# A change to a kernel

A Trainium2 kernel in raw Bass. Each change is traced through the code before it is run; then its result is given, and at the end why.

## The inputs

From the reference program:

~~~python
kernel_name = 'mk_recurrent_d2_jaxref_r8_a1a90c'
~~~

The reference program's inputs, by name, type and shape:

~~~text
L0_attn_x: float32 [4, 1024, 128]
L0_attn_g1: float32 [128]
L0_attn_b1: float32 [128]
L0_attn_Wqkv_a: float32 [128, 384]
L0_attn_bqkv_a: float32 [384]
L0_attn_Wp_a: float32 [128, 128]
L0_attn_bp_a: float32 [128]
L0_attn_Wqkv_s: float32 [128, 384]
L0_attn_bqkv_s: float32 [384]
L0_attn_Wo_s: float32 [128, 128]
L0_attn_bo_s: float32 [128]
L0_attn_Wo: float32 [128, 128]
L0_attn_bo: float32 [128]
L0_attn_gm: float32 [128]
L0_attn_bm: float32 [128]
L0_attn_W1: float32 [128, 512]
L0_attn_b1m: float32 [512]
L0_attn_W2: float32 [512, 128]
L0_attn_b2m: float32 [128]
L0_ffn_W_fc: float32 [512, 128]
L0_ffn_ln_w: float32 [512]
L0_ffn_ln_b: float32 [512]
L0_ffn_W_proj: float32 [128, 512]
L1_attn_wq: float32 [1024, 128]
L1_attn_wk: float32 [1024, 128]
L1_attn_wv: float32 [1024, 128]
L1_attn_wo: float32 [128, 1024]
L1_ffn_w_gate: float32 [352, 128]
L1_ffn_w_up: float32 [352, 128]
L1_ffn_w_down: float32 [128, 352]
~~~

## The kernel

This version passes the check below. Parts that the changes do not touch are left out, as marked.

~~~python
from contextlib import ExitStack
import numpy as np
import concourse.bass as bass
from concourse import mybir
F32 = mybir.dt.float32
BF16 = mybir.dt.bfloat16
I32 = mybir.dt.int32
ALU = mybir.AluOpType
ACT = mybir.ActivationFunctionType
X = mybir.AxisListType.X
NB, L, C = 4, 1024, 128
P = 128
# ... lines 13 to 18 stand in the diff
QB = 16
WIN_SCALE = float(np.float32(1) / np.sqrt(np.float32(E0)))
# ... lines 21 to 28 stand in the diff
    0, 1, 2, 3, 4, 5, 6, 7, 8, 9, 10, 14, 18)
V_N = 22
R_BV, R_BO, R_B2 = 0, 256, 384
R_N = 512
JOBS = (
    [("xaT", "a", 0), ("ks", "a", 1), ("qa", "a", 2), ("ka", "v", 3), ("qs", "a", 1), ("xnT", "v", 0),
     ("v0", "v", 2), ("v1", "v", 3), ("ktok", "a", 0), ("kv", "v", 1),
# ... lines 36 to 48 left out
    def __init__(self, sem, per_seq, before=0):
        self.sem, self.per_seq, self.before = sem, per_seq, before
# ... lines 51 to 70 left out
def place_uses():
# ... lines 72 to 77 left out
    before = []
    last = [u - NU for u in last]
    for u, n in enumerate(size):
        at = first_bank[u]
        before.append(max(last[at:at + n]))
        last[at:at + n] = [u] * n
    return first_bank, before
USE_BANK, USE_BEFORE = place_uses()
V_STEPS = 108
def program(nc, x, head_w, wtab, vtab, rtab, ctab, w_gate, w_up, w_down, out):
    with ExitStack() as ctx:
        def sb(name, shape, dt=F32):
            return ctx.enter_context(nc.sbuf_tensor(name, shape, dt))
        def sem(name):
            return ctx.enter_context(nc.semaphore(name))
        def sig(name, per_seq, before=0):
            return Signal(sem(name), per_seq, before)
        cst = sb("cst", [P, C_N])
        wts = sb("wts", [P, W_N])
# ... lines 97 to 109 stand in the diff
        bsum = sb("bsum", [P, 1])
        ones = sb("ones", [P, P])
# ... lines 112 to 123 left out
        tmp = sb("tmp", [P, T, C])
        st = sb("st", [P, 8, T])
# ... lines 126 to 135 stand in the diff
        NQ = T * FI
        work = sb("work", [P, 4 * NQ])
        kaT, qf, kf, z0, z1, z2, z3, interT, ktok_, state_ = (work[:, k * L:(k + 1) * L] for k in range(10))
        ktok, state = (w.rearrange("p (t c) -> p t c", t=T) for w in (ktok_, state_))
        qa_, qz_, qy_, qs_ = (work[:, k * NQ:(k + 1) * NQ] for k in range(4))
        val = sb("val", [P, T, 2 * C])
        rdenT = sb("rdenT", [P, L])
        winT = sb("winT", [P, L])
        linT = sb("linT", [P, L])
        sumT = sb("sumT", [P, L])
        x1 = sb("x1", [P, T, C])
        s0 = sb("s0", [P, T, C])
        gate = sb("gate", [P, T, C])
        ost = sb("ost", [P, T, C])
        probs = sb("probs", [P, 12 * 512])
        quarter = [probs[:, k * 512:(k + 1) * 512].rearrange("p (j r) -> p j r", j=GH) for k in range(12)]
        pr, ptc, ptp, am, ext = quarter[0:3] + quarter[11:12], quarter[3:5], quarter[5:7], quarter[7:10], quarter[10]
        h_sq = quarter[0:7] + quarter[11:12]
        nmx = sb("nmx", [P, 4, GH])
        den = sb("den", [P, 4, GH])
        rdn = sb("rdn", [P, 4, GH])
        red = sb("red", [P, P])
        poke = sb("poke", [P, 3])
        red2 = sb("red2", [P, P])
        hw = sb("hw", [E1, 4, C])
        G = sb("G", [P, P])
        Bv = sb("Bv", [P, P])
        yT = winT
        Z = linT[:, :].rearrange("p (t c) -> p t c", t=T)
        pb = [probs[:, k * L:(k + 1) * L] for k in range(4)]
        pt = quarter[8:8 + NPT]
# ... lines 167 to 172 stand in the diff
        sg = sb("sg", [P, 2, FI])
        hqT = big0[:, 0:3 * L].rearrange("p (k r) -> p k r", k=3)
        pair = [ctx.enter_context(nc.psum_tensor(f"pair{i}", [P, 2, 512], F32)) for i in range(4)]
# ... lines 176 to 181 left out
        def jtiles(name):
            return tiles(JOBS[JOB[name]][2])
        def bank(n):
            return pair[n // 2][:, n % 2, :]
        def used(name):
            n = USE_BANK[USE[name]]
            return bank(n) if name in range(4) else flat(n // 2)
        loaded = sem("loaded")
        x_in = sig("x_in", 16)
        hw_in = sem("hw_in")
        stored = sig("stored", 16, 16)
        pool_const = sem("pool_const")
        filled = sig("filled", len(JOBS))
        by_v = sig("drained_by_vector", sum(e == "v" for _, e, _ in JOBS))
        by_a = sig("drained_by_scalar", sum(e == "a" for _, e, _ in JOBS))
        v_own = sem("v_own")
        stat_in = sig("stat_in", 5)
        rstd_out = sig("rstd_out", 5)
# ... lines 200 to 206 stand in the diff
        win_exp = sig("win_exp", 32)
        win_rden = sig("win_rden", 32)
# ... lines 209 to 214 stand in the diff
        lin_am = sig("lin_am", 32)
        lin_pv = sig("lin_pv", 32)
        lin_out = sig("lin_out", T)
        fc_full = sig("fc_filled", T)
        fc_gelu = sig("fc_gelu", T)
        hid_mean = sig("hid_mean", 1)
        hid_sq = sig("hid_squares", 1)
        hid_norm = sig("hid_norm", T)
        up_done = sig("up_silu", T)
# ... lines 224 to 237 left out
        set_v = sem("setup_v")
# ... lines 239 to 241 left out
        def drained(eng, b, name):
            k = JOB[name]
            eng.wait_ge(*(by_v if JOBS[k][1] == "v" else by_a)(b, drained_count(k)))
        @block.sync
        def _(sp):
            sp.sem_inc(stored.sem, 16)
            sp.dma_start(cst[:, :], ctab).then_inc(loaded, 16)
# ... lines 249 to 275 left out
        def _(pool):
# ... lines 277 to 288 left out
            with pool.Fori(0, NB) as b:
                steps = [0]
                def step(ins):
                    steps[0] += 1
                    ins.then_inc(p_own.sem, 1)
# ... lines 294 to 305 stand in the diff
                first_norms(b + 1)
                b3 = lambda ap: ap.rearrange("p (n q) -> p n q", q=QB)
                scale = lambda k: qsc[:, k, :].unsqueeze(2).broadcast_to([P, NQ // QB, QB])
# ... lines 309 to 316 left out
                link(pool.tensor_tensor(b3(qa_), b3(qa_), scale(1), ALU.mult))
# ... lines 318 to 320 left out
                for k in range(len(midpoints)):
                    pool.wait_ge(*p_own(b, steps[0]))
                    step(pool.tensor_tensor(qy_, qy_, z[k % 2], ALU.add))
# ... lines 324 to 329 left out
        def _(act):
            act.wait_ge(loaded, 16 * 9)
            for dst, src in ((ident_b, C_ID), (causal_b, C_CAUS)):
                act.activation(dst[:, :], cst[:, src:src + P], ACT.Copy).then_inc(set_a, 1)
            for k in range(2):
# ... lines 335 to 341 stand in the diff
                    act.wait_ge(*filled(b, JOB[name] + 1))
                full("xaT")
                act.activation(xaT[:, :], jflat("xaT"), ACT.Identity, bias=vec[:, V_B1:V_B1 + 1],
                               scale=vec[:, V_G1:V_G1 + 1]).then_inc(by_a.sem, 1)
                def features(job, neg_part, pos_part, bias, minus_bias, scale):
                    full(job)
                    act.activation(neg_part[:, :], jflat(job), ACT.Relu, bias=minus_bias, scale=-scale)\
                       .then_inc(feat_neg.sem, 1)
                    act.activation(pos_part[:, :], jflat(job), ACT.Relu, bias=bias, scale=scale).then_inc(by_a.sem, 1)
                    act.wait_ge(*feat_neg(b, 1 if job == "ks" else 2))
                    act.activation(neg_part[:, :], neg_part[:, :], ACT.Exp, scale=-1.0).then_inc(feat_exp.sem, 1)
                features("ks", z2, z3, vec[:, V_BKS:V_BKS + 1], bks_neg[:, 0:1], 1.0)
                full("qa")
                for j in range(GH):
                    ins = act.activation(qam[:, :, j, :], jtiles("qa"), ACT.Identity, bias=bqa_m[:, j:j + 1],
                                         scale=hmask_s[:, j:j + 1])
                ins.then_inc(by_a.sem, 1)
# ... lines 359 to 365 stand in the diff
                    S = pair[s % 2][:, :, :].rearrange("p a n -> p (a n)").rearrange("p (j k) -> p j k", j=GH)
                    for j in range(GH):
# ... lines 368 to 373 stand in the diff
                    act.wait_ge(*fc_full(b, t + 1))
                    act.activation(hid[:, t, :], bank(4 + t % 2), ACT.Gelu, accum_out=hst[:, 0, t:t + 1])\
                       .then_inc(fc_gelu.sem, 1)
                act.wait_ge(*hid_mean(b, 1))
                for t in range(T):
                    ins = act.activation(h_sq[t].rearrange("p j r -> p (j r)"), hid[:, t, :], ACT.Square, bias=hst[:, 1, t:t + 1],
                                         accum_out=hst[:, 2, t:t + 1])
                ins.then_inc(hid_sq.sem, 1)
                def drain_fT(f):
                    full(f"fT_{f}")
                    act.activation(hidT[:, f, :], jflat(f"fT_{f}"), ACT.Identity,
                                   bias=vec[:, V_LNB + f:V_LNB + f + 1],
                                   scale=vec[:, V_LNW + f:V_LNW + f + 1]).then_inc(by_a.sem, 1)
                full("sumT")
                act.activation(sumT[:, :], jflat("sumT"), ACT.Identity, bias=bsum[:, 0:1]).then_inc(by_a.sem, 1)
# ... lines 389 to 391 left out
                act.activation(gate[:, :, :], jtiles("ffn"), ACT.Silu).then_inc(by_a.sem, 1)
                full("hT")
                act.activation(xaT[:, :], jflat("hT"), ACT.Identity, bias=vec[:, V_BM:V_BM + 1],
                               scale=vec[:, V_GM:V_GM + 1]).then_inc(by_a.sem, 1)
                for f in range(FB):
                    full(f"w1_{f}")
                    act.activation(h1T[:, f, :], jflat(f"w1_{f}"), ACT.Gelu,
                                   bias=vec[:, V_B1M + f:V_B1M + f + 1]).then_inc(by_a.sem, 1)
# ... lines 400 to 412 left out
                def l1_head(i, first):
                    for u, use in enumerate(USES):
                        if use == "Y":
                            act.wait_ge(u_full, i * NU + u + 1)
                            act.activation(yT[:, :], used("Y"), ACT.Copy, scale=L1_SCALE).then_inc(u_free, 1)
# ... lines 418 to 425 left out
                        else:
                            k, w = ORDER.index(use), (use + 1) * P
                            act.wait_ge(l_max, i * T + k + 1)
                            act.activation(pb[k % 4][:, 0:w], used(use)[:, 0:w], ACT.Exp,
                                           bias=nm1[:, use:use + 1], accum_out=dn1[:, use:use + 1])\
# ... lines 431 to 434 left out
                for k in range(3):
                    n = min(P, FI - k * P)
                    full(f"hqT_{k}")
                    act.activation(hqT[0:n, k, :], jflat(f"hqT_{k}")[0:n, :], ACT.Copy).then_inc(by_a.sem, 1)
                full("down")
                act.activation(gate[:, :, :], jtiles("down"), ACT.Silu).then_inc(by_a.sem, 1)
        @block.vector
        def _(dve):
            own = [0]
            def bc(ap, n):
                return ap.unsqueeze(2).broadcast_to([P, ap.shape[1], n])
            def bcm(ap, n):
                return ap.unsqueeze(1).broadcast_to([P, n, ap.shape[1]])
# ... lines 448 to 474 left out
            for k, w in enumerate((W_FC, W_PROJ)):
                dve.tensor_reduce(rsum[:, k:k + 1], wts[:, w:w + FF], X, ALU.add, apply_absolute_value=True)\
                   .then_inc(set_v, 1)
            dve.wait_ge(set_pe, 1)
            slink(dve.tensor_scalar(half[:, 0:2], bank(0)[:, 0:2], 1.0 / (FF * C), 1e-6, ALU.mult, ALU.add))
            slink(dve.tensor_scalar(half[:, 2:4], half[:, 0:2], -0.5, None, ALU.mult))
            slink(dve.tensor_scalar(half[:, 0:2], half[:, 0:2], 0.5, None, ALU.mult))
            for k, w in enumerate((W_FC, W_PROJ)):
                m = wts[:, w:w + FF]
                slink(dve.tensor_scalar(qa_[:, 0:FF], m, half[:, 2 + k:3 + k], None, ALU.is_lt))
# ... lines 485 to 491 stand in the diff
            dve.tensor_scalar(bqs_neg[:, :], vec[:, V_BQS:V_BQS + 1], -WIN_SCALE, None, ALU.mult).then_inc(set_v, 1)
            dve.tensor_scalar(bks_neg[:, :], vec[:, V_BKS:V_BKS + 1], -1.0, None, ALU.mult).then_inc(set_v, 1)
            dve.tensor_tensor(bsum[:, :], vec[:, V_BPA:V_BPA + 1], vec[:, V_BOS:V_BOS + 1], ALU.add).then_inc(set_v, 1)
            dve.wait_ge(set_a, 5)
# ... lines 496 to 502 stand in the diff
                n = min(P, FI - k * P)
                dve.tensor_copy(wgT[:, 0, k * P:k * P + n], bank(2 + k)[:, 0:n]).then_inc(set_v, 1)
                dve.tensor_copy(wgT[:, 1, k * P:k * P + n], bank(2 + k)[:, P:P + n]).then_inc(set_v, 1)
                dve.tensor_copy(wdT[0:n, k, :], bank(2 + k)[0:n, 2 * P:3 * P]).then_inc(set_v, 1)
            dve.wait_ge(t_full, 1)
            dve.tensor_copy(G[:, :], bank(4)[:, 0:P]).then_inc(t_free, 1)
            dve.wait_ge(t_full, 2)
            dve.tensor_copy(Bv[:, :], bank(5)[:, 0:P]).then_inc(t_free, 1)
            setup_steps = own[0]
            def center(link, b, k, src):
                link(dve.tensor_reduce(st[:, 0, :], src, X, ALU.add))
# ... lines 514 to 520 left out
            def first_norms(link, b):
                dve.wait_ge(*x_in(b, 16))
                center(link, b, 0, xs[:, :, :])
                dve.tensor_tensor(xn[:, :, :], xc[:, :, :], bc(st[:, 3, :], C), ALU.mult).then_inc(xn_ready.sem, 1)
                link(dve.tensor_tensor(st[:, 1, :], st[:, 3, :], st[:, 3, :], ALU.mult))
                link(dve.scalar_tensor_tensor(st[:, 7, :], st[:, 6, :], 1.0 / C, st[:, 1, :], ALU.mult, ALU.mult))
                dve.tensor_scalar(st[:, 4, :], st[:, 7, :], LN_EPS, None, ALU.add).then_inc(stat_in.sem, 1)
                dve.wait_ge(*rstd_out(b, 2))
                dve.wait_ge(*xn_ready(b, 1))
                dve.tensor_tensor(xa[:, :, :], xn[:, :, :], bc(st[:, 5, :], C), ALU.mult).then_inc(xn_ready.sem, 1)
            first_norms(slink, 0)
            setup_steps = own[0]
            with dve.Fori(0, NB) as b:
                own[0] = 0
                def link(ins):
                    own[0] += 1
                    ins.then_inc(v_own, 1)
# ... lines 538 to 543 stand in the diff
                for k, (pos_part, ee, ff) in enumerate(((z3, z2, kf), (z1, z0, qf))):
                    if k:
                        full("xnT")
                        dve.tensor_copy(xnT[:, :], jflat("xnT")).then_inc(by_v.sem, 1)
                    dve.wait_ge(*feat_exp(b, k + 1))
                    dve.scalar_tensor_tensor(ff[:, :], ee[:, :], 0.0001, pos_part[:, :], ALU.add, ALU.add)\
                       .then_inc(feat.sem, 1)
                for k in range(2):
                    full(f"v{k}")
                    dve.tensor_tensor(val[:, 4 * k:4 * k + 4, :],
                                      jflat(f"v{k}").rearrange("p (t n) -> p t n", n=2 * C),
                                      bcm(row[:, R_BV:R_BV + 2 * C], 4), ALU.add).then_inc(by_v.sem, 1)
                full("kv")
                dve.tensor_tensor(tmp[:, 0:T - 1, :], jtiles("kv")[:, 0:T - 1, :],
                                  bcm(cst[:, C_BLK:C_BLK + P], T - 1), ALU.mult).then_inc(by_v.sem, 1)
                def beside_window(s):
                    if s == 1:
                        drained(dve, b, "kv")
                        link(dve.tensor_copy(state[:, 1, :], tmp[:, 0, :]))
                    if 2 <= s < T:
                        if s > 2:
                            dve.wait_ge(*state_step(b, s - 2))
                        dve.tensor_tensor(state[:, s, :], state[:, s - 1, :], tmp[:, s - 1, :], ALU.add)\
                           .then_inc(state_step.sem, 1)
                    if s == T:
                        dve.wait_ge(*feat(b, 2))
# ... lines 570 to 581 stand in the diff
                    n = s // 4
                    S = pair[s % 2][:, :, :].rearrange("p a n -> p (a n)").rearrange("p (j k) -> p j k", j=GH)
                    if s < 3:
                        scores_there(s)
                        own[0] += 1
                        dve.memset(poke[:, s:s + 1], 0.0).then_inc(v_own, 1)
                    before = S[:, :, 0:P] if n else bcm(neg[:, :], GH)
                    link(dve.copy_predicated(S[:, :, P:2 * P], bcm(cst[:, C_JGT:C_JGT + P].bitcast(I32), GH), before))
                    dve.tensor_reduce(nmx[:, s % 4, :], S[:, :, P:2 * P], X, ALU.max, negate=True)\
                       .then_inc(win_max.sem, 1)
                def win_recip(s):
                    dve.wait_ge(*win_exp(b, s + 1))
                    dve.reciprocal(rdn[:, s % 4, :], den[:, s % 4, :]).then_inc(win_rden.sem, 1)
                def win_evac(s):
                    dve.wait_ge(*win_tr(b, s + 1))
# ... lines 597 to 610 stand in the diff
                    dve.tensor_reduce(winT[:, n * P:(n + 1) * P], pick(n), X, ALU.add).then_inc(win_out.sem, 1)
                for s in range(4 * T + 5):
                    if 1 <= s <= 4 * T:
                        win_recip(s - 1)
                    if 3 <= s < 4 * T + 3:
                        win_evac(s - 3)
                    if s < 4 * T:
                        win_front(s)
                    if s >= 8 and s % 4 == 0:
                        win_extract(s // 4 - 2)
                    beside_window(s)
                def lin_evac(s):
                    dve.wait_ge(*lin_a(b, s + 1))
                    if s >= 3:
                        dve.wait_ge(*lin_pv(b, s - 2))
                    dve.tensor_tensor(am[s % 3][:, :, :], bank(s % 4).rearrange("p (j r) -> p j r", j=GH),
                                      bcm(cst[:, C_KLE:C_KLE + P], GH), ALU.mult).then_inc(lin_am.sem, 1)
                def lin_extract(n):
                    at = slice(n * P, (n + 1) * P)
                    dve.wait_ge(*lin_pv(b, 4 * n + 4))
                    link(dve.tensor_reduce(red[:, :], pick(n), X, ALU.add))
                    src = red
                    if n:
                        link(dve.tensor_tensor(red2[:, :], red[:, :], interT[:, at], ALU.add))
                        src = red2
                    dve.tensor_tensor(linT[:, at], src[:, :], rdenT[:, at], ALU.mult).then_inc(lin_out.sem, 1)
                full("den")
                link(dve.tensor_scalar(z1[:, :], jflat("den"), 1e-6, None, ALU.add))
                dve.reciprocal(rdenT[:, :], z1[:, :]).then_inc(by_v.sem, 1)
                drained(dve, b, "den")
                drained(dve, b, "inter")
                for s in range(4 * T + 3):
                    if s < 4 * T:
# ... lines 644 to 661 stand in the diff
                dve.tensor_tensor(tmp[:, :, :], jtiles("mixed"), xn[:, :, :], ALU.add).then_inc(by_v.sem, 1)
                drained(dve, b, "mixed")
                link(dve.tensor_tensor(s0[:, :, :], tmp[:, :, :], bcm(row[:, R_BO:R_BO + C], T), ALU.add))
                center(link, b, 3, s0[:, :, :])
                dve.tensor_tensor(xa[:, :, :], xc[:, :, :], bc(st[:, 3, :], C), ALU.mult).then_inc(xn_ready.sem, 1)
                link(dve.tensor_tensor(s0[:, :, :], s0[:, :, :], bcm(row[:, R_B2:R_B2 + C], T), ALU.add))
                full("mlp")
                dve.tensor_tensor(s0[:, :, :], jtiles("mlp"), s0[:, :, :], ALU.add).then_inc(by_v.sem, 1)
                drained(dve, b, "ffn")
                drained(dve, b, "mlp")
                link(dve.tensor_tensor(tmp[:, :, :], s0[:, :, :], gate[:, :, :], ALU.mult))
                link(dve.tensor_tensor(x1[:, :, :], tmp[:, :, :], xs[:, :, :], ALU.add))
                center(link, b, 4, x1[:, :, :])
                dve.tensor_tensor(xn[:, :, :], xc[:, :, :], bc(st[:, 3, :], C), ALU.mult).then_inc(xn_ready.sem, 1)
# ... lines 676 to 679 left out
                fp4(link, xn[:, :, :].rearrange("p t c -> p (t c)"), xa[:, :, :].rearrange("p t c -> p (t c)"),
                    qs_[:, 0:L], L // QB).then_inc(xn_ready.sem, 1)
                def gate_and_up():
# ... lines 683 to 688 left out
                    drained(dve, b, f"gu_{T - 1}")
# ... lines 690 to 712 left out
                def l1_head(i, first):
# ... lines 714 to 716 left out
                    for k in range(T):
# ... lines 718 to 720 left out
                        if k == FOLD_AT:
                            for n, dst in ((T_IDX["G"] + 2, G), (T_IDX["B"] + 2, Bv)):
                                dve.wait_ge(t_full, i * NT + n + 1)
                                dve.tensor_copy(dst[:, :], bank(4 + n % 2)[:, 0:P]).then_inc(t_free, 1)
# ... lines 725 to 748 left out
                dve.tensor_copy(s0[:, :, :], tiles(3)).then_inc(acc_out.sem, 1)
                drained(dve, b, "down")
                dve.wait_ge(*acc_out(b, 1))
                link(dve.tensor_tensor(tmp[:, :, :], s0[:, :, :], gate[:, :, :], ALU.mult))
                dve.wait_ge(*stored(b, 0))
                dve.tensor_tensor(ost[:, :, :], tmp[:, :, :], x1[:, :, :], ALU.add).then_inc(ready, 1)
                assert own[0] == V_STEPS, own[0]
        @block.tensor
        def _(pe):
            def mm(o, lhsT, rhs, start=True, stop=True, **kw):
                return pe.matmul(o, lhsT, rhs, start=start, stop=stop, **kw)
            pe.wait_ge(loaded, 16 * 9)
# ... lines 761 to 767 stand in the diff
                pe.transpose(bank(2 + k)[:, P:2 * P], wnat[:, 1, k, :], ident)
                pe.transpose(bank(2 + k)[0:n, 2 * P:3 * P], wdn[:, k * P:k * P + n], ident).then_inc(set_pe, 1)
            pe.wait_ge(set_a, 5)
            def fold(index, i_wait):
                for k, name in enumerate(("G", "B")):
                    slot = 4 + k % 2 if index is None else 4 + (T_IDX[name] + 2) % 2
                    if index is not None:
                        pe.wait_ge(t_free, index * NT + T_IDX[name] + 2 - 1)
# ... lines 776 to 782 stand in the diff
                    k = before_on_pair(JOB[name])
                    if k is not None:
                        drained(pe, b, JOBS[k][0])
                def end(ins):
                    ins.then_inc(filled.sem, 1)
                def transpose_tiles(name, src):
                    begin(name)
                    for t in range(T):
                        ins = pe.transpose(jtiles(name)[:, t, :], src[:, t, :], ident)
                    end(ins)
                def wide(name, lhsT, rhs):
                    begin(name)
                    for a in range(2):
                        ins = mm(jflat(name)[:, a * 512:(a + 1) * 512], lhsT, rhs[:, a * 512:(a + 1) * 512])
# ... lines 797 to 799 left out
                drained(pe, b, "xaT")
                wide("ks", wts[:, W_QKVS + C:W_QKVS + 2 * C], xaT)
                wide("qa", wts[:, W_QKVA:W_QKVA + C], xaT)
# ... lines 803 to 808 stand in the diff
                        for a, w in enumerate((W_QKVA, W_QKVS)):
                            at = (t % 4) * 2 * C + a * C
                            ins = mm(jflat(f"v{k}")[:, at:at + C], xaT[:, t * P:(t + 1) * P],
# ... lines 812 to 814 left out
                pe.wait_ge(*feat(b, 1))
                for t in range(T):
                    ins = pe.transpose(jtiles("ktok")[:, t, :], kf[:, t * P:(t + 1) * P], ident)
                end(ins)
                begin("kv")
                drained(pe, b, "ktok")
                drained(pe, b, "v1")
                for n in range(T - 1):
                    ins = mm(jtiles("kv")[:, n, :], ktok[:, n, :], val[:, n, C:2 * C])
                end(ins)
                for s in range(4 * T + 4):
                    if s == 1:
# ... lines 827 to 845 stand in the diff
                    u = s - 4
# ... lines 847 to 861 stand in the diff
                begin("inter")
                pe.wait_ge(*state_step(b, T - 2))
                for n in range(1, T):
                    ins = mm(jtiles("inter")[:, n, :], state[:, n, :], qf[:, n * P:(n + 1) * P])
                end(ins)
# ... lines 867 to 876 stand in the diff
                            pe.wait_ge(*fc_gelu(b, s - 1))
                        elif s == 0:
                            drained(pe, b, "den")
                            drained(pe, b, "xnT")
                        mm(bank(4 + s % 2), xnT[:, s * P:(s + 1) * P], wfc).then_inc(fc_full.sem, 1)
                    u = s - 2
                    if 0 <= u:
# ... lines 884 to 887 left out
                        elif u == 0:
                            drained(pe, b, "inter")
                        mm(bank(6 + n % 2)[32 * g:32 * g + 32, :], val[:, n, C + 32 * g:C + 32 * g + 32],
                           am[u % 3][:, :, :].rearrange("p j r -> p (j r)")).then_inc(lin_pv.sem, 1)
# ... lines 892 to 907 left out
                drained(pe, b, "sumT")
# ... lines 909 to 914 left out
                drained(pe, b, "fT_3")
# ... lines 916 to 922 left out
                drained(pe, b, "hT")
# ... lines 924 to 926 left out
                drained(pe, b, "w1_3")
# ... lines 928 to 934 left out
                drained(pe, b, "x1T")
                drained(pe, b, "mlp")
                drained(pe, b, "w1_1")
                def gate_and_up():
                    pe.wait_ge(*xn_ready(b, 5))
                    transpose_tiles("xqT", xa)
                    drained(pe, b, "xqT")
# ... lines 942 to 947 left out
                    drained(pe, b, f"gu_{T - 1}")
# ... lines 949 to 964 left out
                def scores(i, k):
# ... lines 966 to 970 left out
                    S = used(q)
# ... lines 972 to 1043 left out
                drained(pe, b, "hqT_2")
# ... lines 1045 to 1051 left out
                drained(pe, b, "down")
def kernel(**inputs):
# ... lines 1054 to 1061 left out
    wtab = np.concatenate([
# ... lines 1063 to 1065 left out
    vtab = np.stack([a["0_attn_g1"], a["0_attn_b1"], ba[0:C], ba[C:2 * C], bs[0:C], bs[C:2 * C],
# ... lines 1067 to 1069 left out
    rtab = np.concatenate([ba[2 * C:], bs[2 * C:], a["0_attn_bo"], a["0_attn_b2m"]])
    p, f = np.arange(P)[:, None], np.arange(P)[None, :]
    one = np.float32(1)
# ... lines 1073 to 1079 stand in the diff
    arrays = {k: np.ascontiguousarray(v) for k, v in arrays.items()}
    nc = bacc.Bacc("TRN2", target_bir_lowering=False, num_devices=1)
    args = [nc.dram_tensor(k, v.shape, mybir.dt.from_np(v.dtype), kind="ExternalInput").ap()
            for k, v in arrays.items()]
    args.append(nc.dram_tensor("out", (NB, L, C), F32, kind="ExternalOutput").ap())
# ... lines 1085 to 1087 left out
~~~

## The check

Each version is built for the chip and then run in the instruction-level simulator with its race detector on. The run must end, and the outputs must be finite and agree with the reference within bounds. A version can fail by a data race, a semaphore race, a deadlock, NaN or inf, wrong values, a read of memory that it has not written, or a refusal by the build. The simulator fills memory that was never written with NaN and refuses most reads of bytes that still belong to an earlier tile.

## Change 1, to the kernel above

~~~diff
--- before.py
+++ after.py
@@ -13,6 +13,7 @@
 T = L // P
 H0, E0 = 16, 8
 GR, GH = 4, 4
+HH = 2 * GH
 H1, E1 = 16, 64
 FF, FB = 512, 4
 FI = 352
@@ -21,8 +22,8 @@
 L1_SCALE = float(E1) ** -0.5
 NEG = -1e30
 LN_EPS = 1e-5
-C_ID, C_KLE, C_KGT, C_JGT, C_BLK, C_CAUS, C_HM, C_HMS = 0, 128, 256, 384, 512, 640, 768, 772
-C_N = 776
+C_ID, C_KLE, C_KGT, C_JGT, C_BLK, C_CAUS, C_HM, C_HMS, C_H4 = 0, 128, 256, 384, 512, 640, 768, 776, 784
+C_N = 788
 W_QKVA, W_QKVS, W_PA, W_OS, W_O, W_1, W_2, W_FC, W_PROJ = 0, 384, 768, 896, 1024, 1152, 1664, 2176, 2688
 W_N = 3200
 V_G1, V_B1, V_BQA, V_BKA, V_BQS, V_BKS, V_BPA, V_BOS, V_GM, V_BM, V_B1M, V_LNW, V_LNB = (
@@ -97,13 +98,14 @@
         vec = sb("vec", [P, V_N])
         row = sb("row", [P, R_N])
         ident = cst[:, C_ID:C_ID + P]
-        hmask = cst[:, C_HM:C_HM + GH]
-        hmask_s = cst[:, C_HMS:C_HMS + GH]
+        hmask = cst[:, C_HM:C_HM + HH]
+        hmask_s = cst[:, C_HMS:C_HMS + HH]
+        gmask = cst[:, C_H4:C_H4 + GH]
         ident_b = sb("ident_b", [P, P], BF16)
         causal_b = sb("causal_b", [P, P], BF16)
         neg = sb("neg", [P, P])
         mhalf = sb("mhalf", [P, T])
-        bqa_m = sb("bqa_m", [P, GH])
+        bqa_m = sb("bqa_m", [P, HH])
         bqs_s = sb("bqs_s", [P, 1])
         bqs_neg = sb("bqs_neg", [P, 1])
         bks_neg = sb("bks_neg", [P, 1])
@@ -126,10 +128,9 @@
         hst = sb("hst", [P, 5, T])
         xnT = sb("xnT", [P, L])
         xaT = sb("xaT", [P, L])
-        big0 = sb("big0", [P, 4 * L])
-        big1 = sb("big1", [P, 4 * L])
-        qam = big0[:, :].rearrange("p (n j r) -> p n j r", n=T, j=GH)
-        qfm = big1[:, :].rearrange("p (n j r) -> p n j r", n=T, j=GH)
+        big = sb("big", [P, 8 * L])
+        big0, big1 = big[:, 0:4 * L], big[:, 4 * L:8 * L]
+        qam = big[:, :].rearrange("p (n j r) -> p n j r", n=T, j=HH)
         h1T = big0[:, :].rearrange("p (f r) -> p f r", f=FB)
         hid = big0[:, :].rearrange("p (t n) -> p t n", t=T)
         hidT = big1[:, :].rearrange("p (f r) -> p f r", f=FB)
@@ -167,6 +168,8 @@
         nm1 = sb("nm1", [P, T])
         dn1 = sb("dn1", [P, T])
         rd1 = sb("rd1", [P, T])
+        qfm = [w[:, :, :] for w in (x1, s0, gate)]
+        vdiff = interT.rearrange("p (t c) -> p t c", t=T)
         qsc = sb("qsc", [P, 2, NQ // QB])
         hh = big0[:, 0:NQ].rearrange("p (t n) -> p t n", t=T)
         hq = big1[:, 0:NQ].rearrange("p (t n) -> p t n", t=T)
@@ -200,7 +203,7 @@
         xn_ready = sig("xn_ready", 5)
         feat_neg = sig("feat_neg", 2)
         feat_exp = sig("feat_exp", 2)
-        feat = sig("features", 4)
+        feat = sig("features", 3)
         state_step = sig("state_step", T - 2)
         win_scores = sig("win_scores", 32)
         win_max = sig("win_max", 32)
@@ -209,6 +212,10 @@
         win_norm = sig("win_norm", 32)
         win_tr = sig("win_tr", 32)
         win_pt = sig("win_pt", 32)
+        win_pc = sig("win_pc", 32)
+        masked_q = sig("masked_q", 1)
+        vdiff_ready = sig("vdiff_ready", 1)
+        qfm_ready = sig("qfm_ready", T)
         win_pv = sig("win_pv", 32)
         win_out = sig("win_out", T)
         lin_a = sig("lin_a", 32)
@@ -294,12 +301,27 @@
                 def link(ins):
                     step(ins)
                     pool.wait_ge(*p_own(b, steps[0]))
+                drained(pool, b, "v1")
+                pool.tensor_tensor(vdiff[:, 1:T, :], val[:, 1:T, 0:C], val[:, 0:T - 1, 0:C], ALU.subtract)\
+                    .then_inc(vdiff_ready.sem, 1)
+                def mask_queries(n):
+                    if n == 0:
+                        pool.wait_ge(*feat(b, 2))
+                    if n >= 3:
+                        pool.wait_ge(*lin_a(b, 4 * (n - 2)))
+                    pool.tensor_tensor(qfm[n % 3], qf[:, n * P:(n + 1) * P].unsqueeze(1).broadcast_to([P, HH, P]),
+                                       hmask.unsqueeze(2).broadcast_to([P, HH, P]), ALU.mult)\
+                        .then_inc(qfm_ready.sem, 1)
                 for s in range(4 * T):
+                    if s in (12, 18, 24):
+                        mask_queries((s - 12) // 6)
                     pool.wait_ge(*win_rden(b, s + 1))
                     p = pr[s % 4]
                     pool.tensor_tensor(p[:, :, :], p[:, :, :],
                                        rdn[:, s % 4, :].unsqueeze(2).broadcast_to([P, GH, P]),
                                        ALU.mult).then_inc(win_norm.sem, 1)
+                for n in range(3, T):
+                    mask_queries(n)
                 rstd(b, 2, hst[:, 4, :], hst[:, 3, :])
                 for k in range(3, 5):
                     rstd(b, k, st[:, 3, :], st[:, 2, :])
@@ -335,7 +357,7 @@
                 act.activation(qs_[:, k * 3 * P:(k + 1) * 3 * P], wnat[:, k, :, :].rearrange("p t c -> p (t c)"),
                                ACT.Sign).then_inc(set_a, 1)
             act.activation(qs_[:, 6 * P:6 * P + FI], wdn[:, :], ACT.Sign).then_inc(set_a, 1)
-            act.wait_ge(set_v, 12)
+            act.wait_ge(set_v, 16)
             act.sem_inc(u_free, NU)
             with act.Fori(0, NB) as b:
                 def full(name):
@@ -359,7 +381,15 @@
                 features("qs", z0, z1, bqs_s[:, 0:1], bqs_neg[:, 0:1], WIN_SCALE)
                 full("ktok")
                 act.activation(ktok[:, :, :], jtiles("ktok"), ACT.Copy).then_inc(by_a.sem, 1)
+                def copy_transposed(s):
+                    act.wait_ge(*win_tr(b, s + 1))
+                    if s >= 2:
+                        act.wait_ge(*win_pv(b, s - 1))
+                    act.activation(ptp[s % 2][:, :, :].rearrange("p j r -> p (j r)"), bank(4 + s % 2), ACT.Copy)\
+                       .then_inc(win_pc.sem, 1)
                 for s in range(4 * T):
+                    if s >= 3:
+                        copy_transposed(s - 3)
                     act.wait_ge(*win_max(b, s + 1))
                     if s >= 4:
                         act.wait_ge(*win_tr(b, s - 3))
@@ -368,6 +398,8 @@
                         ins = act.activation(pr[s % 4][:, j, :], S[:, j, P:2 * P], ACT.Exp,
                                              bias=nmx[:, s % 4, j:j + 1], accum_out=den[:, s % 4, j:j + 1])
                     ins.then_inc(win_exp.sem, 1)
+                for s in range(4 * T - 3, 4 * T):
+                    copy_transposed(s)
                 full("inter")
                 act.activation(interT[:, P:L], jflat("inter")[:, P:L], ACT.Copy).then_inc(by_a.sem, 1)
                 for t in range(T):
@@ -485,7 +517,7 @@
                 slink(dve.scalar_tensor_tensor(qz_[:, 0:FF], m, half[:, k:k + 1], qa_[:, 0:FF], ALU.is_gt, ALU.subtract))
                 dve.tensor_copy(m, qz_[:, 0:FF]).then_inc(set_v, 1)
                 dve.wait_ge(set_v, 3 + k)
-            for j in range(GH):
+            for j in range(HH):
                 dve.tensor_tensor(bqa_m[:, j:j + 1], hmask_s[:, j:j + 1], vec[:, V_BQA:V_BQA + 1], ALU.mult)\
                    .then_inc(set_v, 1)
             dve.tensor_scalar(bqs_s[:, :], vec[:, V_BQS:V_BQS + 1], WIN_SCALE, None, ALU.mult).then_inc(set_v, 1)
@@ -496,7 +528,7 @@
             for k in range(2):
                 src = wnat[:, k, :, :].rearrange("p t c -> p (t c)")
                 fp4(slink, src, src, qs_[:, k * 3 * P:(k + 1) * 3 * P], 3 * P // QB).then_inc(set_v, 1)
-                dve.wait_ge(set_v, 13 + k)
+                dve.wait_ge(set_v, 17 + k)
             fp4(slink, wdn[:, :], wdn[:, :], qs_[:, 6 * P:6 * P + FI], FI // QB).then_inc(set_v, 1)
             for k in range(3):
                 dve.wait_ge(set_pe, 2 + k)
@@ -538,6 +570,11 @@
                     dve.wait_ge(v_own, b * V_STEPS + (setup_steps + own[0]))
                 def full(name):
                     dve.wait_ge(*filled(b, JOB[name] + 1))
+                full("qa")
+                for j in range(GH, HH):
+                    ins = dve.tensor_scalar(qam[:, :, j, :], jtiles("qa"), hmask_s[:, j:j + 1], bqa_m[:, j:j + 1],
+                                            ALU.mult, ALU.add)
+                ins.then_inc(masked_q.sem, 1)
                 full("ka")
                 dve.tensor_scalar(kaT[:, :], jflat("ka"), vec[:, V_BKA:V_BKA + 1], None, ALU.add)\
                    .then_inc(by_v.sem, 1)
@@ -570,12 +607,6 @@
                         link(dve.tensor_tensor_scan(z0[:, :], kf[:, :], kf[:, :], 0.0, ALU.add, ALU.bypass))
                     if s == T + 1:
                         dve.tensor_tensor(z2[:, :], z0[:, :], qf[:, :], ALU.mult).then_inc(feat.sem, 1)
-                    if T + 2 <= s < T + 2 + GH:
-                        j = s - T - 2
-                        ins = dve.tensor_scalar(qfm[:, :, j, :], qf[:, :].rearrange("p (n r) -> p n r", n=T),
-                                                hmask[:, j:j + 1], None, ALU.mult)
-                        if j == GH - 1:
-                            ins.then_inc(feat.sem, 1)
                 def scores_there(s):
                     dve.wait_ge(*win_scores(b, s + 1))
                 def win_front(s):
@@ -597,14 +628,13 @@
                     if s >= 2:
                         dve.wait_ge(*win_pv(b, s - 1))
                     t = bank(4 + s % 2).rearrange("p (j r) -> p j r", j=GH)
-                    dve.tensor_tensor(ptp[s % 2][:, :, :], t, bcm(cst[:, C_KGT:C_KGT + P], GH), ALU.mult)
                     if s + 3 < 4 * T:
                         scores_there(s + 3)
                     dve.tensor_tensor(ptc[s % 2][:, :, :], t, bcm(cst[:, C_KLE:C_KLE + P], GH), ALU.mult)\
                        .then_inc(win_pt.sem, 1)
                 def pick(n):
                     link(dve.tensor_tensor(ext[:, :, :], bank(6 + n % 2).rearrange("p (j r) -> p j r", j=GH),
-                                           bc(hmask, P), ALU.mult))
+                                           bc(gmask, P), ALU.mult))
                     return ext[:, :, :].rearrange("p j r -> p r j")
                 def win_extract(n):
                     dve.wait_ge(*win_pv(b, 4 * n + 4))
@@ -644,18 +674,18 @@
                         lin_evac(s)
                     if s >= 6 and s % 4 == 2 and s // 4 - 1 < T:
                         lin_extract(s // 4 - 1)
-                    if s == 13:
+                    if s == 10:
                         dve.wait_ge(*fc_gelu(b, T))
                         dve.tensor_scalar(hst[:, 1, :], hst[:, 0, :], -1.0 / FF, None, ALU.mult)\
                            .then_inc(hid_mean.sem, 1)
-                    if s == 19:
+                    if s == 24:
                         dve.wait_ge(*hid_sq(b, 1))
                         dve.tensor_scalar(hst[:, 3, :], hst[:, 2, :], 1.0 / FF, LN_EPS, ALU.mult, ALU.add)\
                            .then_inc(stat_in.sem, 1)
-                    if s == 21:
+                    if s == 27:
                         dve.wait_ge(*rstd_out(b, 3))
-                    if 21 <= s < 21 + T:
-                        t = s - 21
+                    if 27 <= s < 27 + T:
+                        t = s - 27
                         dve.tensor_scalar(hid[:, t, :], hid[:, t, :], hst[:, 1, t:t + 1], hst[:, 4, t:t + 1],
                                           ALU.add, ALU.mult).then_inc(hid_norm.sem, 1)
                 full("mixed")
@@ -761,7 +791,7 @@
             pe.wait_ge(pool_const, 4)
             pe.wait_ge(set_v, 2)
             mm(bank(0)[:, 0:2], ones[:, :], rsum[:, :]).then_inc(set_pe, 1)
-            pe.wait_ge(set_v, 15)
+            pe.wait_ge(set_v, 19)
             for k in range(3):
                 n = min(P, FI - k * P)
                 pe.transpose(bank(2 + k)[:, 0:P], wnat[:, 0, k, :], ident)
@@ -776,7 +806,7 @@
                     if k == 0:
                         pe.wait_ge(hw_in, i_wait)
                     mm(bank(slot)[:, 0:P], hw[:, 2 * k, :], hw[:, 2 * k + 1, :]).then_inc(t_full, 1)
-            pe.wait_ge(set_v, 24)
+            pe.wait_ge(set_v, 28)
             fold(None, 16)
             with pe.Fori(0, NB) as b:
                 def begin(name):
@@ -803,6 +833,7 @@
                 wide("ka", wts[:, W_QKVA + C:W_QKVA + 2 * C], xaT)
                 wide("qs", wts[:, W_QKVS:W_QKVS + C], xaT)
                 transpose_tiles("xnT", xn)
+                pe.wait_ge(*masked_q(b, 1))
                 for k in range(2):
                     begin(f"v{k}")
                     for t in range(4 * k, 4 * k + 4):
@@ -827,19 +858,20 @@
                         drained(pe, b, "kv")
                     if s < 4 * T:
                         n, g = s // 4, s % 4
-                        rows = slice(32 * g, 32 * g + 32)
+                        rows, j0 = slice(64 * (g // 2), 64 * (g // 2) + 64), GH * (g % 2)
                         if s >= 2:
                             pe.wait_ge(*win_exp(b, s - 1))
                         S = pair[s % 2][:, :, :].rearrange("p a n -> p (a n)").rearrange("p (j k) -> p j k", j=GH)
                         lo = (n - 1) * P if n else 0
                         for j in range(GH):
-                            ins = mm(S[:, j, (0 if n else P):2 * P], qam[rows, n, j, :], kaT[rows, lo:(n + 1) * P])
+                            ins = mm(S[:, j, (0 if n else P):2 * P], qam[rows, n, j0 + j, :], kaT[rows, lo:(n + 1) * P])
                         ins.then_inc(win_scores.sem, 1)
                     t = s - 3
                     if 0 <= t < 4 * T:
                         pe.wait_ge(*win_norm(b, t + 1))
                         if t >= 2:
                             pe.wait_ge(*win_pt(b, t - 1))
+                            pe.wait_ge(*win_pc(b, t - 1))
                         for j in range(GH):
                             ins = pe.transpose(bank(4 + t % 2)[:, j * P:(j + 1) * P], pr[t % 4][:, j, :], ident)
                         ins.then_inc(win_tr.sem, 1)
@@ -847,15 +879,22 @@
                     if 0 <= u < 4 * T:
                         n, g = u // 4, u % 4
                         pe.wait_ge(*win_pt(b, u + 1))
+                        pe.wait_ge(*win_pc(b, u + 1))
+                        if u == 4:
+                            pe.wait_ge(*vdiff_ready(b, 1))
                         if g == 0 and n >= 2:
                             pe.wait_ge(*win_out(b, n - 1))
                         o = bank(6 + n % 2)[32 * g:32 * g + 32, :]
                         ch = slice(32 * g, 32 * g + 32)
-                        ins = mm(o, val[:, n, ch], ptc[u % 2][:, :, :].rearrange("p j r -> p (j r)"), stop=(n == 0))
+                        own_part = ptc[u % 2][:, :, :].rearrange("p j r -> p (j r)")
+                        whole = ptp[u % 2][:, :, :].rearrange("p j r -> p (j r)")
                         if n:
-                            ins = mm(o, val[:, n - 1, ch], ptp[u % 2][:, :, :].rearrange("p j r -> p (j r)"), start=False)
+                            mm(o, vdiff[:, n, ch], own_part, stop=False)
+                            ins = mm(o, val[:, n - 1, ch], whole, start=False)
+                        else:
+                            ins = mm(o, val[:, n, ch], own_part)
                         ins.then_inc(win_pv.sem, 1)
-                pe.wait_ge(*feat(b, 4))
+                pe.wait_ge(*feat(b, 3))
                 pe.wait_ge(*win_exp(b, 4 * T))
                 wide("den", cst[:, C_BLK:C_BLK + P], z2)
                 pe.wait_ge(*win_out(b, T))
@@ -867,10 +906,13 @@
                 for s in range(4 * T + 2):
                     if s < 4 * T:
                         n, g = s // 4, s % 4
-                        rows = slice(32 * g, 32 * g + 32)
+                        rows, j0 = slice(64 * (g // 2), 64 * (g // 2) + 64), GH * (g % 2)
                         if s >= 4:
                             pe.wait_ge(*lin_am(b, s - 3))
-                        mm(bank(s % 4), kf[rows, n * P:(n + 1) * P], qfm[rows, n, :, :].rearrange("p j r -> p (j r)"))\
+                        if g == 0:
+                            pe.wait_ge(*qfm_ready(b, n + 1))
+                        mm(bank(s % 4), kf[rows, n * P:(n + 1) * P],
+                           qfm[n % 3][rows, j0:j0 + GH, :].rearrange("p j r -> p (j r)"))\
                             .then_inc(lin_a.sem, 1)
                     if s < T:
                         if s >= 2:
@@ -1073,7 +1115,8 @@
     ctab = np.concatenate([
         (p == f) * one, (p <= f) * one, (p > f) * one, (f > p) * one, (p // E0 == f // E0) * one,
         (f > p) * np.float32(NEG),
-        (p % 32 // E0 == f[:, 0:GH]) * one, (p % 32 // E0 == f[:, 0:GH]) * np.float32(WIN_SCALE)],
+        (p % 64 // E0 == f[:, 0:HH]) * one, (p % 64 // E0 == f[:, 0:HH]) * np.float32(WIN_SCALE),
+        (p % 32 // E0 == f[:, 0:GH]) * one],
         axis=1).astype(np.float32)
     arrays = {"x": a["0_attn_x"], "head_w": hw, "wtab": wtab, "vtab": vtab, "rtab": rtab, "ctab": ctab,
               "w_gate": a["1_ffn_w_gate"], "w_up": a["1_ffn_w_up"], "w_down": a["1_ffn_w_down"]}
~~~

### Trace

1. The hunks, in order.
- Constants: `HH = 8`, `C_HMS` 776, `C_H4` 784, `C_N` 788; `hmask`, `hmask_s`, `bqa_m` widen to 8; new `gmask`.
- `big` [P, 8L] holds `big0`, `big1`; `qam` covers all of it.
- `qfm` becomes `x1`, `s0`, `gate`; `vdiff` aliases `interT`.
- `feat` 4 to 3; new `win_pc`, `masked_q`, `vdiff_ready`, `qfm_ready`.
- GpSimd: writes `vdiff` and `qfm[n % 3]`.
- ScalarE: `set_v` 16; `copy_transposed` reads `bank(4 + s % 2)` into `ptp`.
- VectorE setup: 8 `bqa_m` writes, `set_v` 17 + k.
- VectorE loop: `qam[:, :, 4:8]` from `jtiles("qa")`; `qfm` and `ptp` writes removed; `pick` uses `gmask`; stat steps move to 10, 24, 27.
- TensorE: `set_v` 19, 28; 64-row operands; new waits; PV through `vdiff`.
- `ctab`: three mask blocks.

2. `set_v` counts. Four more increments come from the `bqa_m` loop: 2 + 2 + 8 + 4 = 16, then `fp4` gives 17, 18, 19, then 9 copies give 28. All four waits match. `ctab` width is 6·128 + 8 + 8 + 4 = 788.

3. Space. `big` is 32 KiB, the same as `big0` plus the old `big1`; `cst` and `bqa_m` grow by 64 bytes. The declared semaphores grow by four.

4. Per-trip signal counts. `feat`: two feature writes plus `z2` make 3, and TensorE waits `feat(b, 3)`. `win_pc`: s = 3..31 copies 0..28, the tail copies 29..31, 32 in all. `qfm_ready`: s = 12, 18, 24 give n = 0, 1, 2, the tail gives 3..7, 8 in all. No `link` is added or removed on VectorE, so `V_STEPS` stays 108.

5. Is the new PV sum right? With t the transposed probabilities, the old sum is val[n]·(t·KLE) + val[n-1]·(t·KGT). The new sum is (val[n] − val[n-1])·(t·KLE) + val[n-1]·t, equal because KLE + KGT = 1. Heads: g = 1 takes rows 0..63, `j0` = 4, mask p % 64 // 8 in 4..7, that is partitions 32..63. g = 2 takes rows 64..127, `j0` = 0, partitions 64..95. The values agree with the old layout, and `gmask` is the old `hmask`.

6. Who reads the "qa" banks, and in what order? ScalarE: `full("qa")`, then four `act.activation(qam[:, :, j, :], jtiles("qa"), ...)`. VectorE, new: `full("qa")`, then four `dve.tensor_scalar(qam[:, :, j, :], jtiles("qa"), ...)`. The job entry `("qa", "a", 2)` puts both on pair 2, banks 4 and 5, all 128 partitions. Both engines wait only on `filled(b, 3)`. ScalarE does not wait on `masked_q`, and VectorE has no `drained(dve, b, "qa")` before its reads. On trip b = 0 VectorE reaches `full("qa")` straight after `first_norms(slink, 0)`, so both read streams are released by one increment. The Trainium skill, "PSUM — Partial Sum Buffer", states that two engines on one bank and quadrant at once raise a collision error, a ScalarE read against a VectorE read included, and that the rule is to guard by bank. These two reads are unordered on banks 4 and 5. The writes go to disjoint `j` slices of `qam` and do not overlap. The overwrite of pair 2 by "v0" is closed by `pe.wait_ge(*masked_q(b, 1))` and `begin`.

7. The same question for the transposed probabilities. ScalarE `copy_transposed(s)` waits `win_tr(b, s + 1)` and `win_pv(b, s - 1)`, then reads `bank(4 + s % 2)`. VectorE `win_evac(s)` waits the same two values, then reads `t = bank(4 + s % 2)`. For s = 0 both read bank 4 after `win_tr` = 1; for s = 15, bank 5 after 16; for s = 31, bank 5 after 32. Can the other chains order them? In loop step s + 3 VectorE issues `win_evac(s)` before `win_front(s + 3)`, and ScalarE issues `copy_transposed(s)` before `act.wait_ge(*win_max(b, s + 4))`. The latest VectorE signal ScalarE has seen is `win_max` of s + 2, issued before `win_evac(s)`. The latest ScalarE signal VectorE has seen is `win_exp` of s + 2 through `win_recip(s + 2)`, which precedes the copy. Neither waits on `win_pt` or `win_pc` of the other. So a second unordered pair of reads on one bank stands, 32 times a trip.

8. `ptp` itself. The write waits `win_pv(b, s - 1)`, the last reader of that slot; TensorE reads after `win_pc(b, u + 1)`; the bank refill waits `win_pc(b, t - 1)`. The slot is fully guarded.

9. `vdiff`. GpSimd writes n = 1..7 after `drained(pool, b, "v1")`; VectorE writes "v0" ahead of "v1" and the `by_v` count includes both increments. TensorE first reads at u = 4 behind `vdiff_ready`; n = 0 is never read. ScalarE rewrites `interT` after `full("inter")`, which TensorE signals after all PV matmuls, and the Trainium skill, "TensorE: Matmul & The Clock Gate", states that matmuls complete in program order. The earlier trip's users of `work` (`qy_`, `qs_`) lie before "v1" through the TensorE chain; part of that chain is left out. All operands are SBUF, legal for GpSimd.

10. `qfm` on `x1`, `s0`, `gate`. Each is [P, 8, 128], matching [P, HH, P]. Reuse at n = 3 waits `lin_a(b, 4)`, the four reads of n = 0; n = 7 waits `lin_a(b, 20)`, the reads of n = 4. The previous trip's last reads of `s0`, `gate`, `x1` are on VectorE: `s0` and `gate` are linked, and the `ost` write signals `ready`. GpSimd writes `x1` only after `feat(b, 2)`, a later VectorE signal with linked steps absent between; the first write also follows `win_rden(b, 12)`. Whether the detector accepts that for the `ost` read of `x1` is something the Trainium skill does not say. This is a lesser risk.

11. Deadlock? GpSimd runs the tail masks before `rstd(b, 2, ...)`. `mask_queries(7)` needs `lin_a` 20, which needs `lin_am` 16, VectorE step 15, well before the `rstd_out(b, 3)` wait at s = 27. At s = 10 `fc_gelu(b, 8)` needs TensorE steps 0..7, which need `lin_am` 4 and `qfm_ready` 2, both earlier. Steps 27..34 fit in `range(35)`. In the window loop ScalarE's copy of s needs `win_tr` s + 1, issued in TensorE step s + 3, whose waits are `win_exp` s + 2 and `win_pc` s − 1, both earlier on ScalarE. No cycle forms.

12. `h_sq` includes `ptc`, `ptp` and `pr`; the squares wait `hid_mean`, now at lin step 10, after all PV work. `am` and `ext` are outside `h_sq`, so the earlier start touches nothing live.

13. Weighing. Counts, values and waits on SBUF close. Two PSUM accesses stay open on every schedule: the ScalarE and VectorE reads of pair 2 in step 6, met first on trip 0, and those of banks 4 and 5 in step 7. Both are read against read, so the outcome depends on the detector counting that as a bank conflict; the change looks aimed at parallel reads, and a detector that only pairs writes would pass it, with `x1` the remaining risk. The check names PSUM bank conflicts among data races and the hardware rule covers reads, so the forecast is a data race at the "qa" drain.

Verdict before the run: it fails with a data race (chance of passing: 30 in 100).

### Result

The version failed with a data race.

~~~text
PsumBankConflict: PSUM bank conflict (core 0): Activation READ(pair2) and the earlier DVE READ(pair2) both use PSUM bank 4, partitions 0-31, and nothing orders them: the earlier instruction is DVE instruction #94 and engine Activation is only synchronized with DVE instructions through #90.
Prior Instruction I-1239 : DVE TensorScalarPtr out=[dt.float32@big_set+896:[[8192, 128], [1024, 8], [1, 128]]] in=[dt.float32@pair2_set:[[1024, 128], [1, 1024]], dt.float32@cst_set+783:[[788, 128], [1, 1]], dt.float32@bqa_m_set+7:[[8, 128], [1, 1]]] op0=AluOpType.mult reverse0=False op1=AluOpType.add reverse1=False apply_transpose=False is_tensor_scalar_addr=False is_scalar_tensor_tensor=False is_tensor_tensor_scan=False negate_second_output=False  update:S[masked_q]++1
Current Instruction I-420 : ACT Activation wait:S[filled]>=R[Activation_tmp_417] out=[dt.float32@big_set:[[8192, 128], [1024, 8], [1, 128]]] in=[dt.float32@pair2_set:[[1024, 128], [1, 1024]], dt.float32@bqa_m_set:[[8, 128], [1, 1]], dt.float32@cst_set+776:[[788, 128], [1, 1]], 0] func=ActivationFunctionType.Identity 
~~~

## Trying a fix

Step 6 found it: Activation I-420 (`qam` j = 0) meets DVE I-1239 (offset 896 = 7·128, so j = 7) on pair2, bank 4, ordered only through #90. VectorE must wait for `drained` "qa". Step 7's twin reads need `win_evac` behind `win_pc`.

~~~diff
--- before.py
+++ after.py
@@ -572,4 +572,5 @@
                     dve.wait_ge(*filled(b, JOB[name] + 1))
                 full("qa")
+                drained(dve, b, "qa")
                 for j in range(GH, HH):
                     ins = dve.tensor_scalar(qam[:, :, j, :], jtiles("qa"), hmask_s[:, j:j + 1], bqa_m[:, j:j + 1],
@@ -626,4 +627,5 @@
                 def win_evac(s):
                     dve.wait_ge(*win_tr(b, s + 1))
+                    dve.wait_ge(*win_pc(b, s + 1))
                     if s >= 2:
                         dve.wait_ge(*win_pv(b, s - 1))
~~~

Both pairs of reads become ordered, ScalarE first. The "qa" drain needs no later VectorE signal. Copy s precedes ScalarE's wait for `win_max` s + 4, and its transposes need only `win_exp` s + 2 and `win_norm` s + 1, so no cycle forms. Neither wait changes `V_STEPS` or a signal total. The remaining risk is a hidden fault in the reused `x1`, `vdiff` or the left-out lines; it looks small. Chance of passing: 85 in 100.

The patched version passed the check.

The pass confirms the cure for "qa": ScalarE reads first, then VectorE. `win_evac` behind `win_pc` orders step 7's reads, though no run tested that hunk alone; the chip was not run. Both drains give up overlap. "must wait" is too strong: ScalarE waiting for `masked_q` also orders "qa". "need only `win_exp` s + 2 and `win_norm` s + 1" is false: they also need `win_pt` and `win_pc` s − 1, both earlier.

## Why change 1 failed

The deciding rule comes from the Trainium skill, "PSUM — Partial Sum Buffer": two engines may not use one bank and quadrant at once, read against read included. The page reports measured collision errors and wrong read data for this pairing, so a chip would be harmed whenever the two reads use one bank and quadrant at the same time (not run). Before the change only ScalarE read the "qa" result and only VectorE the transposed probabilities.

The trace in hindsight. Steps 6 and 7 decided it and hold: step 6 found the reported conflict, and step 7 found the second unordered pair. One sentence of step 13 is false: the check as printed lists data races but does not name PSUM bank conflicts. Some lists of waits are short, and none changes the outcome. In step 7, `win_evac(s)` for s < 29 also waits in `scores_there(s + 3)` before its read; TensorE issues those scores before the transposes of s, so that wait orders nothing against the copy. In step 11, TensorE's transposes in step s + 3 also wait for `win_norm` s + 1 and `win_pt` s − 1, which close no cycle.

The message settles the doubt of step 13: the detector does count two reads as a bank conflict. Step 7's conflict was never reported by itself, because the first run stopped before it and the patched version orders it. The patched version keeps `qfm` on `x1` and passes, so the detector accepts the order that step 10 doubted.

Left-out lines carried parts of three steps: the bank mapping of `jtiles` in step 6, confirmed by the message; the earlier users of `work` in step 9; and in step 11 the TensorE waits before the `lin_pv` matmul, which `lin_am` 4 does not include. The pass reports no fault in the last two.

To carry over. When a PSUM drain is shared between ScalarE and VectorE, list the bank and quadrant that each reads. Disjoint outputs do not help: the reads need different banks or quadrants, or a wait between the two engines. The same rule holds for any two of TensorE, ScalarE and VectorE, for reads and writes alike.
